# First version of a raw-Bass kernel for the four-layer residual GNN: edge network, online segment softmax by scans, one-hot scatter matmuls and node updates, synchronised by hand

A Trainium2 kernel in raw Bass, reviewed for correctness before it was run.

## The reference

~~~python
import numpy as np
import jax
import jax.numpy as jnp
def _softmax(x, axis=-1):
    return jax.nn.softmax(x, axis=axis)
def _gelu(x):
    return jax.nn.gelu(x, approximate=True)
def _silu(x):
    return jax.nn.silu(x)
def _sigmoid(x):
    return jax.nn.sigmoid(x)
def _layernorm(x, axis=-1, eps=1e-05):
    m = jnp.mean(x, axis=axis, keepdims=True)
    v = jnp.var(x, axis=axis, keepdims=True)
    return (x - m) / jnp.sqrt(v + eps)
def _scatter_add(tgt, idx, src, axis=0):
    return tgt.at[idx].add(src)
def _segment_sum(src, seg, n):
    return jax.ops.segment_sum(src, seg, n)
kernel_name = 'mk_gnn_resnorm_d4_gnn_r32_36c5e9'
def setup_inputs(seed: int=0):
    np.random.seed(seed)
    _w = jnp.asarray
    def _rec_inputs():
        import jax
        import jax.numpy as jnp
        _gk = jax.random.key(seed)
        x = -0.0004402 + 1 * jax.random.normal(jax.random.fold_in(_gk, 1), (3125, 16), jnp.float32)
        _s = jax.random.randint(jax.random.fold_in(_gk, 2), (50000,), 0, 3125, jnp.int32)
        _d = jax.random.randint(jax.random.fold_in(_gk, 3), (50000,), 0, 3125, jnp.int32)
        _loop = jnp.arange(3125, dtype=jnp.int32)
        src = jnp.concatenate([_s, _d, _loop])
        dst = jnp.concatenate([_d, _s, _loop])
        _o = jnp.argsort(dst, stable=True)
        src = src[_o]
        dst = dst[_o]
        edge_attr_16 = -3.57403e-05 + 0.999761 * jax.random.normal(jax.random.fold_in(_gk, 12), (103125, 16), jnp.float32)
        edge_attr_6 = jax.random.uniform(jax.random.fold_in(_gk, 13), (103125, 6), jnp.float32, 0.0, 1)
        return (x, src, dst, edge_attr_16, edge_attr_6)
    x, src, dst, edge_attr_16, edge_attr_6 = _rec_inputs()
    def _L0_gnn_setup():
        import jax, jax.numpy as jnp
        import numpy as np
        N_NODES = 30000
        N_EDGES = 9375
        IN_FEATS = 16
        OUT_FEATS = 16
        EDGE_DIM = 16
        key = jax.random.key(seed)
        ks = jax.random.split(key, 8)
        feat = jax.random.normal(ks[0], (N_NODES, IN_FEATS), dtype=jnp.float32)
        efeat = jax.random.normal(ks[1], (N_EDGES, EDGE_DIM), dtype=jnp.float32)
        W_msg = jax.random.normal(ks[2], (EDGE_DIM, IN_FEATS * OUT_FEATS), dtype=jnp.float32) * 0.1
        b_msg = jnp.zeros((IN_FEATS * OUT_FEATS,), dtype=jnp.float32)
        W_attn = jax.random.normal(ks[3], (EDGE_DIM, IN_FEATS * OUT_FEATS), dtype=jnp.float32) * 0.1
        b_attn = jnp.zeros((IN_FEATS * OUT_FEATS,), dtype=jnp.float32)
        src = jax.random.randint(ks[4], (N_EDGES,), 0, N_NODES, dtype=jnp.int32)
        dst = jax.random.randint(ks[5], (N_EDGES,), 0, N_NODES, dtype=jnp.int32)
        return {'feat': feat, 'efeat': efeat, 'W_msg': W_msg, 'b_msg': b_msg, 'W_attn': W_attn, 'b_attn': b_attn, 'src': src, 'dst': dst}
    _L0_gnn_all = _L0_gnn_setup()
    _L0_gnn_in = {k: v for k, v in _L0_gnn_all.items() if k in ('W_msg', 'b_msg', 'W_attn', 'b_attn')}
    del _L0_gnn_all
    def _L1_gnn_setup():
        import jax, jax.numpy as jnp
        import numpy as np
        LATENT = 16
        KDIM = 128
        EDIM = 6
        DEPTH = 4
        N_NODES = 50000
        N_EDGES = 25000
        def _kernel_net(edge_attr, kW1, kb1, kW2, kb2, kW3, kb3):
            h = jax.nn.gelu(edge_attr @ kW1 + kb1)
            h = jax.nn.gelu(h @ kW2 + kb2)
            return h @ kW3 + kb3
        key = jax.random.key(seed)
        ks = jax.random.split(key, 12)
        inp = {'nodes': jax.random.normal(ks[0], (N_NODES, LATENT), dtype=jnp.float32), 'edge_index': jax.random.randint(ks[1], (2, N_EDGES), 0, N_NODES, dtype=jnp.int64), 'edge_attr': jax.random.uniform(ks[2], (N_EDGES, EDIM), dtype=jnp.float32), 'kW1': jax.random.normal(ks[3], (EDIM, KDIM), dtype=jnp.float32) / np.sqrt(EDIM), 'kb1': jnp.zeros((KDIM,), dtype=jnp.float32), 'kW2': jax.random.normal(ks[4], (KDIM, KDIM), dtype=jnp.float32) / np.sqrt(KDIM), 'kb2': jnp.zeros((KDIM,), dtype=jnp.float32), 'kW3': jax.random.normal(ks[5], (KDIM, LATENT * LATENT), dtype=jnp.float32) / np.sqrt(KDIM), 'kb3': jnp.zeros((LATENT * LATENT,), dtype=jnp.float32), 'root_W': jax.random.normal(ks[6], (DEPTH, LATENT, LATENT), dtype=jnp.float32) / np.sqrt(LATENT), 'root_b': jnp.zeros((DEPTH, LATENT), dtype=jnp.float32)}
        return inp
    _L1_gnn_all = _L1_gnn_setup()
    _L1_gnn_in = {k: v for k, v in _L1_gnn_all.items() if k in ('kW1', 'kb1', 'kW2', 'kb2', 'kW3', 'kb3', 'root_W', 'root_b')}
    del _L1_gnn_all
    def _L2_gnn_setup():
        import jax, jax.numpy as jnp
        import numpy as np
        N_NODES = 6250
        N_EDGES = 100000
        F_IN = 16
        N_CLASSES = 16
        def _gin_conv(x, src, dst, eps, wa, ba, wb, bb, n_nodes):
            agg = jax.ops.segment_sum(x[src], dst, num_segments=n_nodes)
            h = (1.0 + eps) * x + agg
            h = jax.nn.relu(h @ wa + ba) @ wb + bb
            return h
        key = jax.random.key(seed)
        ks = jax.random.split(key, 8)
        s = 1.0 / np.sqrt(F_IN)
        return {'x': jax.random.normal(ks[0], (N_NODES, F_IN), dtype=jnp.float32), 'edge_index': jax.random.randint(ks[1], (2, N_EDGES), 0, N_NODES, dtype=jnp.int32), 'eps1': jnp.zeros((), dtype=jnp.float32), 'w1a': jax.random.normal(ks[2], (F_IN, 16), dtype=jnp.float32) * s, 'b1a': jnp.zeros((16,), dtype=jnp.float32), 'w1b': jax.random.normal(ks[3], (16, 16), dtype=jnp.float32) * 0.25, 'b1b': jnp.zeros((16,), dtype=jnp.float32), 'eps2': jnp.zeros((), dtype=jnp.float32), 'w2a': jax.random.normal(ks[4], (16, N_CLASSES), dtype=jnp.float32) * 0.25, 'b2a': jnp.zeros((N_CLASSES,), dtype=jnp.float32), 'w2b': jax.random.normal(ks[5], (N_CLASSES, N_CLASSES), dtype=jnp.float32) * 0.25, 'b2b': jnp.zeros((N_CLASSES,), dtype=jnp.float32)}
    _L2_gnn_all = _L2_gnn_setup()
    _L2_gnn_in = {k: v for k, v in _L2_gnn_all.items() if k in ('eps1', 'w1a', 'b1a', 'w1b', 'b1b', 'eps2', 'w2a', 'b2a', 'w2b', 'b2b')}
    del _L2_gnn_all
    def _L3_gnn_setup():
        import jax, jax.numpy as jnp
        import numpy as np
        N_NODES = 3125
        N_EDGES = 50000
        IN_DIM = 16
        OUT_DIM = 16
        E_DIM = 6
        EDGE_H = 64
        BN_EPS = 1e-05
        key = jax.random.key(seed)
        ks = jax.random.split(key, 8)
        h = jax.random.normal(ks[0], (N_NODES, IN_DIM), dtype=jnp.float32)
        efeat = jax.random.normal(ks[1], (N_EDGES, E_DIM), dtype=jnp.float32)
        src = jax.random.randint(ks[2], (N_EDGES,), 0, N_NODES, dtype=jnp.int32)
        dst = jax.random.randint(ks[3], (N_EDGES,), 0, N_NODES, dtype=jnp.int32)
        W1 = jax.random.normal(ks[4], (E_DIM, EDGE_H), dtype=jnp.float32) * 0.1
        b1 = jnp.zeros((EDGE_H,), dtype=jnp.float32)
        W2 = jax.random.normal(ks[5], (EDGE_H, IN_DIM * OUT_DIM), dtype=jnp.float32) * 0.1
        b2 = jnp.zeros((IN_DIM * OUT_DIM,), dtype=jnp.float32)
        bias = jnp.zeros((OUT_DIM,), dtype=jnp.float32)
        gamma = jnp.ones((OUT_DIM,), dtype=jnp.float32)
        beta = jnp.zeros((OUT_DIM,), dtype=jnp.float32)
        return {'h': h, 'efeat': efeat, 'src': src, 'dst': dst, 'W1': W1, 'b1': b1, 'W2': W2, 'b2': b2, 'bias': bias, 'gamma': gamma, 'beta': beta}
    _L3_gnn_all = _L3_gnn_setup()
    _L3_gnn_in = {k: v for k, v in _L3_gnn_all.items() if k in ('W1', 'b1', 'W2', 'b2', 'bias', 'gamma', 'beta')}
    del _L3_gnn_all
    return {'x': x, 'src': src, 'dst': dst, 'edge_attr_16': edge_attr_16, 'edge_attr_6': edge_attr_6, 'L0_gnn_W_msg': _L0_gnn_in['W_msg'], 'L0_gnn_b_msg': _L0_gnn_in['b_msg'], 'L0_gnn_W_attn': _L0_gnn_in['W_attn'], 'L0_gnn_b_attn': _L0_gnn_in['b_attn'], 'L1_gnn_kW1': _L1_gnn_in['kW1'], 'L1_gnn_kb1': _L1_gnn_in['kb1'], 'L1_gnn_kW2': _L1_gnn_in['kW2'], 'L1_gnn_kb2': _L1_gnn_in['kb2'], 'L1_gnn_kW3': _L1_gnn_in['kW3'], 'L1_gnn_kb3': _L1_gnn_in['kb3'], 'L1_gnn_root_W': _L1_gnn_in['root_W'], 'L1_gnn_root_b': _L1_gnn_in['root_b'], 'L2_gnn_eps1': _L2_gnn_in['eps1'], 'L2_gnn_w1a': _L2_gnn_in['w1a'], 'L2_gnn_b1a': _L2_gnn_in['b1a'], 'L2_gnn_w1b': _L2_gnn_in['w1b'], 'L2_gnn_b1b': _L2_gnn_in['b1b'], 'L2_gnn_eps2': _L2_gnn_in['eps2'], 'L2_gnn_w2a': _L2_gnn_in['w2a'], 'L2_gnn_b2a': _L2_gnn_in['b2a'], 'L2_gnn_w2b': _L2_gnn_in['w2b'], 'L2_gnn_b2b': _L2_gnn_in['b2b'], 'L3_gnn_W1': _L3_gnn_in['W1'], 'L3_gnn_b1': _L3_gnn_in['b1'], 'L3_gnn_W2': _L3_gnn_in['W2'], 'L3_gnn_b2': _L3_gnn_in['b2'], 'L3_gnn_bias': _L3_gnn_in['bias'], 'L3_gnn_gamma': _L3_gnn_in['gamma'], 'L3_gnn_beta': _L3_gnn_in['beta']}
def reference(x, src, dst, edge_attr_16, edge_attr_6, L0_gnn_W_msg, L0_gnn_b_msg, L0_gnn_W_attn, L0_gnn_b_attn, L1_gnn_kW1, L1_gnn_kb1, L1_gnn_kW2, L1_gnn_kb2, L1_gnn_kW3, L1_gnn_kb3, L1_gnn_root_W, L1_gnn_root_b, L2_gnn_eps1, L2_gnn_w1a, L2_gnn_b1a, L2_gnn_w1b, L2_gnn_b1b, L2_gnn_eps2, L2_gnn_w2a, L2_gnn_b2a, L2_gnn_w2b, L2_gnn_b2b, L3_gnn_W1, L3_gnn_b1, L3_gnn_W2, L3_gnn_b2, L3_gnn_bias, L3_gnn_gamma, L3_gnn_beta):
    import jax
    import jax.numpy as jnp
    def _L0_gnn_ref(feat, efeat, W_msg, b_msg, W_attn, b_attn, src, dst):
        import jax, jax.numpy as jnp
        import numpy as np
        N_NODES = 30000
        N_EDGES = 9375
        IN_FEATS = 16
        OUT_FEATS = 16
        EDGE_DIM = 16
        N, in_f = feat.shape
        E = efeat.shape[0]
        w_m = (efeat @ W_msg + b_msg).reshape(E, in_f, -1)
        w_a = (efeat @ W_attn + b_attn).reshape(E, in_f, -1)
        h_src = feat[src][:, :, None]
        e1 = w_m * h_src
        e2 = w_a * h_src
        seg_max = jax.ops.segment_max(e2, dst, num_segments=N)
        ex = jnp.exp(e2 - seg_max[dst])
        denom = jax.ops.segment_sum(ex, dst, num_segments=N)
        attn = ex / denom[dst]
        ft = jax.ops.segment_sum(e1 * attn, dst, num_segments=N)
        return ft.sum(axis=1)
    def _L1_gnn_ref(nodes, edge_attr, kW1, kb1, kW2, kb2, kW3, kb3, root_W, root_b, edge_index):
        import jax, jax.numpy as jnp
        import numpy as np
        LATENT = 16
        KDIM = 128
        EDIM = 6
        DEPTH = 4
        N_NODES = 50000
        N_EDGES = 25000
        def _kernel_net(edge_attr, kW1, kb1, kW2, kb2, kW3, kb3):
            h = jax.nn.gelu(edge_attr @ kW1 + kb1)
            h = jax.nn.gelu(h @ kW2 + kb2)
            return h @ kW3 + kb3
        src, dst = (edge_index[0], edge_index[1])
        n = nodes.shape[0]
        w = _kernel_net(edge_attr, kW1, kb1, kW2, kb2, kW3, kb3).reshape(-1, LATENT, LATENT)
        deg = jax.ops.segment_sum(jnp.ones((src.shape[0],), nodes.dtype), dst, num_segments=n)
        inv_deg = jnp.where(deg > 0, 1.0 / jnp.maximum(deg, 1.0), 0.0)[:, None]
        for i in range(DEPTH):
            msg = jnp.einsum('ei,eio->eo', nodes[src], w)
            agg = jax.ops.segment_sum(msg, dst, num_segments=n)
            agg = agg * inv_deg
            nodes = jax.nn.gelu(agg + nodes @ root_W[i] + root_b[i])
        return nodes
    def _L2_gnn_ref(x, edge_index, eps1, w1a, b1a, w1b, b1b, eps2, w2a, b2a, w2b, b2b):
        import jax, jax.numpy as jnp
        import numpy as np
        N_NODES = 6250
        N_EDGES = 100000
        F_IN = 16
        N_CLASSES = 16
        def _gin_conv(x, src, dst, eps, wa, ba, wb, bb, n_nodes):
            agg = jax.ops.segment_sum(x[src], dst, num_segments=n_nodes)
            h = (1.0 + eps) * x + agg
            h = jax.nn.relu(h @ wa + ba) @ wb + bb
            return h
        src, dst = (edge_index[0], edge_index[1])
        n = x.shape[0]
        h = jax.nn.relu(_gin_conv(x, src, dst, eps1, w1a, b1a, w1b, b1b, n))
        h = _gin_conv(h, src, dst, eps2, w2a, b2a, w2b, b2b, n)
        return jax.nn.log_softmax(h, axis=1)
    def _L3_gnn_ref(h, efeat, src, dst, W1, b1, W2, b2, bias, gamma, beta):
        import jax, jax.numpy as jnp
        import numpy as np
        N_NODES = 3125
        N_EDGES = 50000
        IN_DIM = 16
        OUT_DIM = 16
        E_DIM = 6
        EDGE_H = 64
        BN_EPS = 1e-05
        E = efeat.shape[0]
        N = h.shape[0]
        w = jax.nn.relu(efeat @ W1 + b1) @ W2 + b2
        w = w.reshape(E, IN_DIM, OUT_DIM)
        msg = jnp.einsum('ei,eio->eo', h[src], w)
        agg = jax.ops.segment_sum(msg, dst, num_segments=N)
        deg = jax.ops.segment_sum(jnp.ones((E,), h.dtype), dst, num_segments=N)
        out = agg / jnp.maximum(deg, 1.0)[:, None] + bias
        r = jax.nn.relu(out)
        mean = jnp.mean(r, axis=0)
        var = jnp.mean((r - mean) ** 2, axis=0)
        return (r - mean) * jax.lax.rsqrt(var + BN_EPS) * gamma + beta
    edge_index = jnp.stack([src, dst])
    x = _layernorm(x + _L0_gnn_ref(x, edge_attr_16, L0_gnn_W_msg, L0_gnn_b_msg, L0_gnn_W_attn, L0_gnn_b_attn, src, dst), axis=-1)
    x = _layernorm(x + _L1_gnn_ref(x, edge_attr_6, L1_gnn_kW1, L1_gnn_kb1, L1_gnn_kW2, L1_gnn_kb2, L1_gnn_kW3, L1_gnn_kb3, L1_gnn_root_W, L1_gnn_root_b, edge_index), axis=-1)
    x = _layernorm(x + _L2_gnn_ref(x, edge_index, L2_gnn_eps1, L2_gnn_w1a, L2_gnn_b1a, L2_gnn_w1b, L2_gnn_b1b, L2_gnn_eps2, L2_gnn_w2a, L2_gnn_b2a, L2_gnn_w2b, L2_gnn_b2b), axis=-1)
    x = _layernorm(x + _L3_gnn_ref(x, edge_attr_6, src, dst, L3_gnn_W1, L3_gnn_b1, L3_gnn_W2, L3_gnn_b2, L3_gnn_bias, L3_gnn_gamma, L3_gnn_beta), axis=-1)
    return x
_drawn_inputs = setup_inputs
def setup_inputs(seed=0):
    import zlib
    import numpy as np
    out = dict(_drawn_inputs(seed))
    spreads = {'L0_gnn_b_msg': (0.0, 0.1),
     'L0_gnn_b_attn': (0.0, 0.1),
     'L1_gnn_kb1': (0.0, 0.1),
     'L1_gnn_kb2': (0.0, 0.1),
     'L1_gnn_kb3': (0.0, 0.1),
     'L1_gnn_root_b': (0.0, 0.1),
     'L2_gnn_b1a': (0.0, 0.761),
     'L2_gnn_b1b': (0.0, 0.548),
     'L2_gnn_b2a': (0.0, 2.0),
     'L2_gnn_b2b': (0.0, 0.8),
     'L3_gnn_b1': (0.0, 0.1),
     'L3_gnn_b2': (0.0, 0.1),
     'L3_gnn_bias': (0.0, 0.1),
     'L3_gnn_gamma': (1.0, 0.2),
     'L3_gnn_beta': (0.0, 0.1)}
    factors = {}
    for name, (base, spread) in spreads.items():
        noise = np.random.default_rng([zlib.crc32(name.encode()), seed]).standard_normal(out[name].shape)
        drawn = base * np.exp(spread * noise) if base else spread * noise
        out[name] = jnp.asarray(drawn.astype(out[name].dtype))
    for name, factor in factors.items():
        out[name] = (out[name] * factor).astype(out[name].dtype)
    return out
~~~

## The kernel

A first version; none has passed the check yet.

The kernel runs all four graph layers on one core over dst-sorted edges, in 202 chunks of 512. The L1 edge network's hidden activations are computed once and stored to DRAM. Layer 0 gets its per-destination softmax from running max and sum scans that reset where a segment starts. Aggregation multiplies a low-part one-hot matrix by messages spread over the high part of dst, accumulating in one PSUM bank. Every engine follows the same `pipeline` helper, with monotone counting semaphores and double-buffered slots.

~~~python
import concourse.bass as bass
from concourse import mybir
from contextlib import ExitStack
N = 3125
E = 103125
F = 16
P = 128
HI = -(-N // P)
NF = HI * F
NPAD = HI * P
CH = 512
TPC = CH // P
C = 2 * (-(-E // (2 * CH)))
T = C * TPC
EP = C * CH
W = F * F
HALF = W // 2
KD = 128
EH = 64
D16, D6 = 16, 6
DEPTH = 4
LN_EPS = 1e-5
BN_EPS = 1e-5
NEG = -3.0e38
PHASES = 1 + DEPTH + 2 + 1
L0, L1, L2, L3 = 0, 1, 1 + DEPTH, 3 + DEPTH
W_ROOT, W_1A, W_1B, W_2A, W_2B, NWM = 0, 4, 5, 6, 7, 8
B_ROOT, B_1A, B_1B, B_2A, B_2B, B_BIAS, B_GAMMA, B_BETA, NBR = 0, 4, 5, 6, 7, 8, 9, 10, 11
K_ID, K_IOTA, K_SEL, K_VALID, NK = 0, P, 2 * P, 2 * P + F, 2 * P + F + HI
def pipeline(eng, stages, lead=2):
    for c in range(lead):
        for stage, lag in stages:
            if c >= lag:
                stage(c - lag, (c - lag) % 2, (c - lag) // 2)
    with eng.Fori(0, (C - lead) // 2) as i:
        for j in range(2):
            for stage, lag in stages:
                at = lead + j - lag
                stage(i * 2 + at, at % 2, i + at // 2)
    last = max(lag for _, lag in stages)
    for c in range(C, C + last):
        for stage, lag in stages:
            if c - lag < C:
                stage(c - lag, (c - lag) % 2, (c - lag) // 2)
def gnn_resnorm(nc, x, src_t, dst_t, dst_next_t, dst_row, dst_prev_row, ef16, ef6, w_attn, w_msg,
                kw1, kw2, kb2, kw3, kb3, l3w1, l3w2, node_w, node_b, eps, consts, out):
    f32, bf16, i32 = mybir.dt.float32, mybir.dt.bfloat16, mybir.dt.int32
    ALU, ACT, X = mybir.AluOpType, mybir.ActivationFunctionType, mybir.AxisListType.X
    v, s, g, te = nc.vector, nc.scalar, nc.gpsimd, nc.tensor
    tables = [x] + [nc.dram_tensor(f"node_table_{p}", (NPAD, F), f32, kind="Internal").ap()
                    for p in range(1, PHASES)]
    start_d = nc.dram_tensor("start_mask", (EP,), f32, kind="Internal").ap()
    h2_d = nc.dram_tensor("edge_hidden", (C, P, CH), f32, kind="Internal").ap()
    ctx = ExitStack()
    with ctx:
        def sb(name, shape, dt=f32):
            return ctx.enter_context(nc.sbuf_tensor(name, shape, dt))
        def sem(name):
            return ctx.enter_context(nc.semaphore(name))
        def sems(name, n):
            return [sem(f"{name}_{k}") for k in range(n)]
        src_sb = sb("src_sb", [P, T], i32)
        dlo = sb("dlo", [P, T])
        is_end = sb("is_end", [P, T])
        ohi = sb("ohi", [P, T, HI], bf16)
        con = sb("con", [P, NK])
        ident, iota = con[:, K_ID:K_ID + P], con[:, K_IOTA:K_IOTA + P]
        sel, valid = con[:, K_SEL:K_SEL + F], con[:, K_VALID:K_VALID + HI]
        nw = sb("nw", [P, NWM, P])
        nb = sb("nb", [P, NBR, F])
        eps_sb = sb("eps_sb", [P, 2])
        zer = sb("zer", [P, CH])
        ones = sb("ones", [P, P])
        wa_sb = sb("wa_sb", [D16 + 1, W])
        wm_sb = sb("wm_sb", [D16 + 1, W])
        kw1_sb = sb("kw1_sb", [D6 + 1, KD])
        kw2_sb = sb("kw2_sb", [P, KD])
        kb2_sb = sb("kb2_sb", [P, 1])
        kw3_sb = sb("kw3_sb", [P, W])
        l3w1_sb = sb("l3w1_sb", [D6 + 1, EH])
        l3w2_sb = sb("l3w2_sb", [EH + 1, W])
        kb3_rows = sb("kb3_rows", [P, W], bf16)
        ones_rows = sb("ones_rows", [P, P], bf16)
        xn = sb("xn", [P, CH])
        nodes = sb("nodes", [P, CH])
        zt_sb = sb("zt_sb", [P, CH])
        t1 = sb("t1", [P, CH])
        t2 = sb("t2", [P, CH])
        st = sb("st", [P, 6, HI])
        fs = sb("fs", [P, 4, F])
        inv_deg = sb("inv_deg", [P, HI])
        inv_deg1 = sb("inv_deg1", [P, HI])
        idx = sb("idx", [P, 2, TPC], i32)
        xg = sb("xg", [P, 2, TPC * F])
        mv = sb("mv", [P, 2, TPC, NF + HI])
        oh = sb("oh", [P, 2, TPC * P])
        msg = sb("msg", [P, TPC, F])
        arena = sb("arena", [P, 23 * 2 * CH + 2])
        def area(k, n=2 * CH):
            return arena[:, k * 2 * CH:k * 2 * CH + n]
        dst_i = area(0, T).bitcast(i32)
        nxt_i = area(1, T).bitcast(i32)
        row_i = area(2, T).bitcast(i32)
        prv_i = area(3, T).bitcast(i32)
        dhi_i = area(4, T).bitcast(i32)
        dhi = area(5, T)
        start = area(6, T)
        kb3_f = area(7, W)
        kb3_r = area(8, W)
        kb3_h = area(9, W // 2).bitcast(bf16)
        kb3_m = area(10, W // 2).bitcast(bf16)
        e6 = [arena[0:D6 + 1, (15 + k) * 1024:(15 + k) * 1024 + CH] for k in range(2)]
        h1 = [area(11 + k, CH) for k in range(2)]
        h2 = [area(13 + k, CH) for k in range(2)]
        e16 = [arena[0:D16 + 1, k * CH:(k + 1) * CH] for k in range(2)]
        neg = [area(1, CH), arena[:, 3 * CH:4 * CH]]
        xr = [area(2), area(3)]
        e2, u = area(4), area(5)
        e1 = [area(6), area(7)]
        dd = [area(8), area(9)]
        rel = area(10)
        aa, bb = [area(11), area(12)], [area(13), area(14)]
        be, rr = area(15), area(16)
        ss, qq = area(17), area(18)
        res = area(19)
        xe = [arena[:, (21 + k) * 2 * CH + 2:(22 + k) * 2 * CH + 2] for k in range(2)]
        mm = arena[:, 20 * 2 * CH:20 * 2 * CH + 2 * (CH + 1)].rearrange("p (h n) -> p h n", h=2)
        carry = sb("carry", [P, 4])
        hb = [area(k, CH) for k in range(4)]
        prod = area(4)
        h3 = [arena[0:EH + 1, (5 + k) * 2 * CH:(5 + k) * 2 * CH + CH] for k in range(2)]
        m6 = [arena[0:D6 + 1, (7 + k) * 2 * CH:(7 + k) * 2 * CH + CH] for k in range(2)]
        psum = ctx.enter_context(nc.psum_tensor("psum", [P, 8 * CH], f32))
        def bank(k, n=CH):
            return psum[:, k * CH:k * CH + n]
        ps_x, ps_wa, ps_wm = bank(0, 2 * CH), bank(2, 2 * CH), bank(4, 2 * CH)
        ps_msg = bank(6, TPC * F)
        ps_w = [bank(0, 2 * CH), bank(2, 2 * CH)]
        ps_t, ps_o = bank(4), bank(5)
        ps_h3 = [bank(4), bank(5)]
        ps_agg = bank(7)
        loaded = sem("loaded")
        edges_loaded = sem("edges_loaded")
        consts_made = sem("consts_made")
        start_made = sem("start_made")
        start_stored = sem("start_stored")
        setup_chain = sem("setup_chain")
        setup_done = sem("setup_done")
        n_e6 = sems("n_e6_loaded", 2)
        n_e6_free = sem("n_e6_free")
        n_h1ps, n_h1, n_h2ps, n_h2 = sem("n_h1ps"), sem("n_h1"), sem("n_h2ps"), sem("n_h2")
        n_h1ps_free, n_h1_free = sem("n_h1ps_free"), sem("n_h1_free")
        n_stored = sems("n_h2_stored", 2)
        idx_ready = sem("idx_ready")
        xg_loaded = sems("xg_loaded", 2)
        xg_free = sem("xg_free")
        mv_ready = sem("mv_ready")
        mv_free = sem("mv_free")
        agg_ready = sem("agg_ready")
        a_e16 = sems("a_e16_loaded", 2)
        a_neg = sems("a_neg_loaded", 2)
        a_e16_free, a_neg_free = sem("a_e16_free"), sem("a_neg_free")
        a_w, a_w_free = sem("a_w_ready"), sem("a_w_free")
        a_xe, a_xe_free = sem("a_xe_ready"), sem("a_xe_free")
        a_x = sem("a_x_ready")
        a_xr, a_xr_free = sem("a_xr_ready"), sem("a_xr_free")
        a_d, a_d_free = sem("a_d_ready"), sem("a_d_free")
        a_ab, a_ab_free = sem("a_ab_ready"), sem("a_ab_free")
        a_act = sem("a_act_chain")
        a_res = sem("a_res_ready")
        a_msg, a_msg_free = sem("a_msg_ready"), sem("a_msg_free")
        a_chain_a, a_chain_b, a_chain_c = sem("a_chain_front"), sem("a_chain_sums"), sem("a_chain_spread")
        hb_loaded = sems("hb_loaded", 2)
        hb_free = sem("hb_free")
        m6_loaded = sems("m6_loaded", 2)
        m6_free = sem("m6_free")
        h3ps_ready, h3ps_free = sem("h3ps_ready"), sem("h3ps_free")
        h3_ready, h3_free = sem("h3_ready"), sem("h3_free")
        bias_rows = sem("bias_rows")
        w_ready = sem("w_ready")
        w_free = sem("w_free")
        m_chain = sem("message_chain")
        z_ready, zt_ready, zt_copied, dense_ready = sem("z_ready"), sem("zt_ready"), sem("zt_copied"), sem("dense_ready")
        col_in, col_out = sem("col_in"), sem("col_out")
        act_in, act_out = sem("act_in"), sem("act_out")
        node_chain = sem("node_chain")
        nodes_ready = sem("nodes_ready")
        table_stored = sem("table_stored")
        out_stored = sem("out_stored")
        N_LOADS = 14
        block = ctx.enter_context(nc.Block())
        @block.sync
        def _(sp):
            for dst_ap, src_ap in ((dst_i, dst_t), (nxt_i, dst_next_t), (row_i, dst_row),
                                   (prv_i, dst_prev_row), (src_sb[:, :], src_t)):
                sp.dma_start(dst_ap, src_ap).then_inc(edges_loaded, 16)
            sp.dma_start(kw1_sb[:, :], kw1).then_inc(loaded, 16)
            sp.dma_start(kw2_sb[:, :], kw2).then_inc(loaded, 16)
            sp.dma_start(kb2_sb[:, :], kb2).then_inc(loaded, 16)
            sp.dma_start(con[:, :], consts).then_inc(loaded, 16)
            sp.dma_start(kw3_sb[:, :], kw3).then_inc(loaded, 16)
            sp.dma_start(kb3_f, kb3.partition_broadcast(P)).then_inc(loaded, 16)
            sp.dma_start(wa_sb[:, :], w_attn).then_inc(loaded, 16)
            sp.dma_start(wm_sb[:, :], w_msg).then_inc(loaded, 16)
            sp.dma_start(l3w1_sb[:, :], l3w1).then_inc(loaded, 16)
            sp.dma_start(l3w2_sb[:, :], l3w2).then_inc(loaded, 16)
            sp.dma_start(nw[:, :, :], node_w).then_inc(loaded, 16)
            sp.dma_start(nb[:, :, :], node_b).then_inc(loaded, 16)
            sp.dma_start(eps_sb[:, :], eps).then_inc(loaded, 16)
            sp.wait_ge(consts_made, 1)
            sp.dma_start(xn[:, 0:(HI - 1) * F].rearrange("p (h f) -> p h f", f=F),
                         x[0:(HI - 1) * P, :].rearrange("(h p) f -> p h f", p=P)).then_inc(loaded, 16)
            sp.dma_start(xn[0:N - (HI - 1) * P, (HI - 1) * F:NF], x[(HI - 1) * P:N, :]).then_inc(loaded, 16)
            sp.wait_ge(start_made, 1)
            sp.dma_start(start_d.rearrange("(p t) -> p t", p=P), start).then_inc(start_stored, 16)
            def load_e6(c, b, r):
                sp.wait_ge(n_e6_free, c + 1)
                sp.dma_start(e6[b], ef6[:, bass.ds(c * CH, CH)]).then_inc(n_e6[b], 16)
            def store_h2(c, b, r):
                sp.wait_ge(n_h2, c + 1)
                sp.dma_start(h2_d[bass.ds(c, 1), :, :].rearrange("o p n -> (o p) n"), h2[b]).then_inc(n_stored[b], 16)
            pipeline(sp, [(load_e6, 0), (store_h2, 2)])
            sp.wait_ge(setup_done, 1)
            sp.wait_ge(start_stored, 16)
            for b in range(2):
                sp.wait_ge(n_stored[b], 16 * (C // 2))
            def load_l0(c, b, r):
                sp.wait_ge(a_e16_free, c + 1)
                sp.dma_start(e16[b], ef16[:, bass.ds(c * CH, CH)]).then_inc(a_e16[b], 16)
                sp.wait_ge(a_neg_free, c + 1)
                sp.dma_start(neg[b], start_d[bass.ds(c * CH, CH)].partition_broadcast(P)).then_inc(a_neg[b], 16)
            pipeline(sp, [(load_l0, 0)])
            for p in range(1, PHASES):
                sp.wait_ge(nodes_ready, p)
                sp.dma_start(tables[p].rearrange("(h p) f -> p h f", p=P),
                             nodes[:, 0:NF].rearrange("p (h f) -> p h f", f=F)).then_inc(table_stored, 16)
                if p < L2:
                    def load_hidden(c, b, r, p=p):
                        sp.wait_ge(hb_free, c + (p - 1) * C + 1)
                        sp.dma_start(hb[b], h2_d[bass.ds(c, 1), :, :].rearrange("o p n -> (o p) n"))\
                          .then_inc(hb_loaded[b], 16)
                    pipeline(sp, [(load_hidden, 0)])
                if p == L3:
                    def load_m6(c, b, r):
                        sp.wait_ge(m6_free, c + 1)
                        sp.dma_start(m6[b], ef6[:, bass.ds(c * CH, CH)]).then_inc(m6_loaded[b], 16)
                    pipeline(sp, [(load_m6, 0)])
            sp.wait_ge(nodes_ready, PHASES)
            sp.dma_start(out[0:(HI - 1) * P, :].rearrange("(h p) f -> p h f", p=P),
                         nodes[:, 0:(HI - 1) * F].rearrange("p (h f) -> p h f", f=F)).then_inc(out_stored, 16)
            sp.dma_start(out[(HI - 1) * P:N, :], nodes[0:N - (HI - 1) * P, (HI - 1) * F:NF]).then_inc(out_stored, 16)
            sp.wait_ge(out_stored, 32)
        @block.gpsimd
        def _(pool):
            pool.wait_ge(edges_loaded, 16 * 5)
            pool.wait_ge(setup_done, 1)
            for p in range(PHASES):
                if p:
                    pool.wait_ge(table_stored, 16 * p)
                def gather(c, b, r, p=p):
                    if p:
                        pool.wait_ge(xg_free, c + (p - 1) * C + 1)
                    elif not (isinstance(c, int) and c < 2):
                        pool.wait_ge(a_xe, c - 1)
                    pool.nop(nofuse=True)
                    g.tensor_copy(idx[:, b, :], src_sb[:, bass.ds(c * TPC, TPC)]).then_inc(idx_ready, 1)
                    pool.wait_ge(idx_ready, c + p * C + 1)
                    pool.nop(nofuse=True)
                    for k in range(TPC):
                        pool.indirect_dma_start(
                            xg[:, b, k * F:(k + 1) * F], None, tables[p],
                            bass.IndirectOffsetOnAxis(ap=idx[:, b, k:k + 1], axis=0)).then_inc(xg_loaded[b], 16)
                def expand(c, b, r):
                    pool.wait_ge(xg_loaded[b], (r + 1) * (16 * TPC))
                    pool.wait_ge(a_xe_free, c + 1)
                    pool.nop(nofuse=True)
                    g.tensor_copy(xe[b].rearrange("p (k i o) -> p k i o", i=F, o=F),
                                  xg[:, b, :].rearrange("p (k i) -> p k i", i=F).unsqueeze(3).broadcast_to([P, TPC, F, F]))\
                     .then_inc(a_xe, 1)
                pipeline(pool, [(gather, 0)] if p else [(gather, 0), (expand, 1)])
        @block.scalar
        def _(act):
            act.sem_inc(n_h1ps_free, 2)
            act.sem_inc(a_d_free, 2)
            act.sem_inc(h3ps_free, 2)
            act.wait_ge(loaded, 16 * (N_LOADS + 1))
            def gelu1(c, b, r):
                act.wait_ge(n_h1ps, c + 1)
                act.wait_ge(n_h1_free, c + 1)
                s.activation(h1[b], bank(b), ACT.Gelu_apprx_tanh).then_inc(n_h1, 1)
            def gelu2(c, b, r):
                act.wait_ge(n_h2ps, c + 1)
                if isinstance(c, int) and c < 2:
                    pass
                else:
                    act.wait_ge(n_stored[b], r * 16)
                s.activation(h2[b], bank(2 + b), ACT.Gelu_apprx_tanh, bias=kb2_sb[:, 0:1]).then_inc(n_h2, 1)
            pipeline(act, [(gelu1, 0), (gelu2, 1)])
            for b in range(2):
                act.wait_ge(n_stored[b], 16 * (C // 2))
            def copy_x(c, b, r):
                act.wait_ge(a_x, c + 1)
                act.wait_ge(a_xr_free, c + 1)
                s.copy(xr[b], ps_x).then_inc(a_xr, 1)
            def exps(c, b, r):
                act.wait_ge(a_d, c + 1)
                act.wait_ge(a_ab_free, c + 1)
                if not (isinstance(c, int) and c < 1):
                    act.wait_ge(a_ab, c)
                s.activation(rel, dd[b], ACT.Relu).then_inc(a_act, 1)
                act.wait_ge(a_act, c * 3 + 1)
                s.activation(bb[b], rel, ACT.Exp, scale=-1.0).then_inc(a_act, 1)
                act.wait_ge(a_act, c * 3 + 2)
                s.activation(rel, dd[b], ACT.Relu, scale=-1.0).then_inc(a_act, 1)
                act.wait_ge(a_act, c * 3 + 3)
                s.activation(aa[b], rel, ACT.Exp, scale=-1.0).then_inc(a_ab, 1)
            pipeline(act, [(copy_x, 0), (exps, 1)])
            n_copy = n_fn = 0
            def copy_zt():
                nonlocal n_copy
                n_copy += 1
                act.wait_ge(zt_ready, n_copy)
                s.copy(zt_sb[:, :], ps_t).then_inc(zt_copied, 1)
            def fn(dst_ap, src_ap, func):
                nonlocal n_fn
                n_fn += 1
                act.wait_ge(act_in, n_fn)
                s.activation(dst_ap, src_ap, func).then_inc(act_out, 1)
            fn(st[:, 3, :], st[:, 2, :], ACT.Sqrt)
            for i in range(DEPTH):
                copy_zt()
                fn(nodes[:, 0:NF], t1[:, 0:NF], ACT.Gelu_apprx_tanh)
            fn(st[:, 3, :], st[:, 2, :], ACT.Sqrt)
            for i in range(4):
                copy_zt()
            fn(t2[:, 0:NF], t1[:, 0:NF], ACT.Exp)
            fn(st[:, 3, :], st[:, 2, :], ACT.Ln)
            fn(st[:, 3, :], st[:, 2, :], ACT.Sqrt)
            act.wait_ge(nodes_ready, L3)
            def relu3(c, b, r):
                act.wait_ge(h3ps_ready, c + 1)
                act.wait_ge(h3_free, c + 1)
                s.activation(h3[b][0:EH, :], ps_h3[b][0:EH, :], ACT.Relu).then_inc(h3_ready, 1)
            pipeline(act, [(relu3, 0)])
            fn(fs[:, 3, :], fs[:, 2, :], ACT.Sqrt)
            fn(st[:, 3, :], st[:, 2, :], ACT.Sqrt)
        @block.tensor
        def _(pe):
            pe.sem_inc(n_e6_free, 2)
            pe.sem_inc(n_h1_free, 2)
            pe.sem_inc(a_e16_free, 2)
            pe.sem_inc(a_xe_free, 2)
            pe.sem_inc(m6_free, 2)
            pe.sem_inc(h3_free, 2)
            pe.sem_inc(hb_free, 2)
            pe.sem_inc(mv_free, 2)
            pe.wait_ge(loaded, 16 * (N_LOADS + 1))
            pe.wait_ge(consts_made, 2)
            def first(c, b, r):
                pe.wait_ge(n_e6[b], r * 16 + 16)
                pe.wait_ge(n_h1ps_free, c + 1)
                te.matmul(bank(b), kw1_sb[:, :], e6[b], start=True, stop=True).then_inc(n_h1ps, 1)
            def second(c, b, r):
                pe.wait_ge(n_h1, c + 1)
                pe.sem_inc(n_e6_free, 1)
                pe.sem_inc(n_h1ps_free, 1)
                if not (isinstance(c, int) and c < 2):
                    pe.wait_ge(n_h2, c - 1)
                te.matmul(bank(2 + b), kw2_sb[:, :], h1[b], start=True, stop=True).then_inc(n_h2ps, 1)
            def third(c, b, r):
                pe.wait_ge(n_h2, c + 1)
                pe.sem_inc(n_h1_free, 1)
            pipeline(pe, [(first, 0), (second, 1), (third, 2)])
            def zero_agg():
                te.matmul(ps_agg[:, 0:NF + HI], ones[:, :], zer[:, 0:NF + HI], start=True, stop=False, skip_group_check=True)
            def project(c, b, r):
                pe.wait_ge(a_e16[b], r * 16 + 16)
                pe.wait_ge(a_w_free, c + 1)
                for h in range(2):
                    te.matmul(ps_wa[:, h * CH:(h + 1) * CH], wa_sb[:, h * HALF:(h + 1) * HALF], e16[b], start=True, stop=True)
                for h in range(2):
                    last = te.matmul(ps_wm[:, h * CH:(h + 1) * CH], wm_sb[:, h * HALF:(h + 1) * HALF], e16[b], start=True, stop=True)
                last.then_inc(a_w, 1)
                pe.wait_ge(a_xe, c + 1)
                if not (isinstance(c, int) and c < 1):
                    pe.wait_ge(a_xr, c)
                for h in range(2):
                    for k in range(TPC):
                        last = te.transpose(ps_x[:, h * CH + k * P:h * CH + (k + 1) * P],
                                            xe[b][:, k * W + h * HALF:k * W + (h + 1) * HALF], ident)
                last.then_inc(a_x, 1)
                pe.wait_ge(a_x, c + 1)
                pe.sem_inc(a_e16_free, 1)
                pe.sem_inc(a_xe_free, 1)
            def reduce_i(c, b, r):
                pe.wait_ge(a_res, c + 1)
                pe.wait_ge(a_msg_free, c + 1)
                for k in range(TPC):
                    for h in range(2):
                        last = te.matmul(ps_msg[:, k * F:(k + 1) * F], res[:, h * CH + k * P:h * CH + (k + 1) * P], sel,
                                         start=(h == 0), stop=(h == 1))
                last.then_inc(a_msg, 1)
            def scatter_of(p, cols):
                def scatter(c, b, r):
                    pe.wait_ge(mv_ready, c + p * C + 1)
                    for k in range(TPC):
                        last = te.matmul(ps_agg[:, 0:cols], oh[:, b, k * P:(k + 1) * P], mv[:, b, k, 0:cols],
                                         start=False, stop=False, skip_group_check=True)
                    last.then_inc(mv_free, 1)
                return scatter
            def end_agg(p):
                te.matmul(ps_agg[:, 0:NF + HI], ones[:, :], zer[:, 0:NF + HI], start=False, stop=True,
                          skip_group_check=True).then_inc(agg_ready, 1)
            pe.wait_ge(n_h2, C)
            zero_agg()
            pipeline(pe, [(project, 0), (reduce_i, 2), (scatter_of(L0, NF + HI), 3)], lead=4)
            end_agg(L0)
            n_dense = 0
            def dense(wi):
                nonlocal n_dense
                n_dense += 1
                pe.wait_ge(z_ready, n_dense)
                for q in range(4):
                    last = te.transpose(ps_t[:, q * P:(q + 1) * P], nodes[:, q * P:(q + 1) * P], ident)
                last.then_inc(zt_ready, 1)
                pe.wait_ge(zt_copied, n_dense)
                for q in range(4):
                    last = te.matmul(ps_o[:, q * P:(q + 1) * P], zt_sb[:, q * P:(q + 1) * P], nw[:, wi, :], start=True, stop=True)
                last.then_inc(dense_ready, 1)
            for p in range(1, PHASES):
                pe.wait_ge(nodes_ready, p)
                zero_agg()
                stages = []
                if p < L2:
                    def weights(c, b, r, p=p, wp=p - 1):
                        pe.wait_ge(hb_loaded[b], (r + (p - 1) * (C // 2) + 1) * 16)
                        pe.wait_ge(w_free, c + wp * C + 1)
                        for k in range(TPC):
                            o = ps_w[b][:, k * W:(k + 1) * W]
                            te.matmul(o, hb[b][:, k * P:(k + 1) * P], kw3_sb[:, :], start=True, stop=False)
                            last = te.matmul(o, ones_rows[:, :], kb3_rows[:, :], start=False, stop=True)
                        last.then_inc(w_ready, 1)
                        pe.wait_ge(w_ready, c + wp * C + 1)
                        pe.sem_inc(hb_free, 1)
                    stages = [(weights, 0)]
                if p == L3:
                    def hidden3(c, b, r):
                        pe.wait_ge(m6_loaded[b], r * 16 + 16)
                        pe.wait_ge(h3ps_free, c + 1)
                        te.matmul(ps_h3[b][0:EH, :], l3w1_sb[:, :], m6[b], start=True, stop=True).then_inc(h3ps_ready, 1)
                    def weights3(c, b, r):
                        pe.wait_ge(h3_ready, c + 1)
                        pe.sem_inc(m6_free, 1)
                        pe.sem_inc(h3ps_free, 1)
                        pe.wait_ge(w_free, c + DEPTH * C + 1)
                        for k in range(TPC):
                            last = te.matmul(ps_w[b][:, k * W:(k + 1) * W], h3[b][:, k * P:(k + 1) * P], l3w2_sb[:, :],
                                             start=True, stop=True)
                        last.then_inc(w_ready, 1)
                        pe.wait_ge(w_ready, c + DEPTH * C + 1)
                        pe.sem_inc(h3_free, 1)
                    pe.wait_ge(bias_rows, 1)
                    stages = [(hidden3, 0), (weights3, 1)]
                pipeline(pe, stages + [(scatter_of(p, NF), 2)])
                end_agg(p)
                if p < L2:
                    dense(W_ROOT + p - 1)
                elif p == L2:
                    dense(W_1A)
                    dense(W_1B)
                elif p == L2 + 1:
                    dense(W_2A)
                    dense(W_2B)
                else:
                    for k in range(2):
                        pe.wait_ge(col_in, k + 1)
                        te.matmul(ps_o[:, 0:NF], ones[:, :], t1[:, 0:NF], start=True, stop=True).then_inc(col_out, 1)
        @block.vector
        def _(dve):
            dve.sem_inc(a_neg_free, 2)
            dve.sem_inc(a_w_free, 1)
            dve.sem_inc(a_xr_free, 2)
            dve.sem_inc(a_ab_free, 2)
            dve.sem_inc(a_msg_free, 1)
            dve.sem_inc(xg_free, 2)
            dve.sem_inc(w_free, 2)
            def linker(chain, base):
                n = [0]
                def done(op, wait=True):
                    n[0] += 1
                    op.then_inc(chain, 1)
                    if wait:
                        dve.wait_ge(chain, base + n[0])
                return done
            done = linker(setup_chain, 0)
            v.memset(xn[:, :], 0.0).then_inc(consts_made, 1)
            done(v.memset(nodes[:, :], 0.0), False)
            done(v.memset(zer[:, :], 0.0), False)
            done(v.memset(ones[:, :], 1.0), False)
            done(v.memset(kb3_rows[:, :], 0.0), False)
            done(v.memset(ones_rows[:, :], 0.0), False)
            done(v.memset(carry[:, :], 0.0), False)
            done(v.memset(st[:, :, :], 0.0))
            dve.wait_ge(loaded, 16 * (N_LOADS + 1))
            done(v.tensor_copy(kb3_h, kb3_f))
            done(v.tensor_tensor(kb3_r, kb3_f, kb3_h, ALU.subtract))
            done(v.tensor_copy(kb3_m, kb3_r))
            done(v.tensor_tensor(kb3_r, kb3_r, kb3_m, ALU.subtract))
            for row, part in ((0, kb3_h), (32, kb3_m), (64, kb3_r)):
                done(v.tensor_copy(kb3_rows[row:row + 1, :], part[row:row + 1, :]))
                done(v.memset(ones_rows[row:row + 1, :], 1.0))
            dve.sem_inc(consts_made, 1)
            dve.wait_ge(edges_loaded, 16 * 5)
            done(v.tensor_tensor(start, row_i, prv_i, ALU.not_equal))
            v.tensor_scalar(start, start, NEG, None, ALU.mult).then_inc(start_made, 1)
            done(v.tensor_tensor(is_end[:, :], dst_i, nxt_i, ALU.not_equal))
            done(v.tensor_scalar(dhi_i, dst_i, 7, None, ALU.arith_shift_right))
            done(v.tensor_copy(dhi, dhi_i))
            done(v.tensor_scalar(dhi_i, dst_i, P - 1, None, ALU.bitwise_and))
            done(v.tensor_copy(dlo[:, :], dhi_i))
            done(v.tensor_tensor(ohi[:, :, :], iota[:, 0:HI].unsqueeze(1).broadcast_to([P, T, HI]),
                                 dhi.unsqueeze(2).broadcast_to([P, T, HI]), ALU.is_equal))
            dve.wait_ge(start_stored, 16)
            for b in range(2):
                dve.wait_ge(n_stored[b], 16 * (C // 2))
            done(v.memset(mm[:, :, 0:1], 0.0))
            dve.sem_inc(setup_done, 1)
            def spread(c, b, p, done, m_ap):
                dve.wait_ge(mv_free, c + p * C + 1)
                hot = ohi[:, bass.ds(c * TPC, TPC), :]
                done(v.tensor_tensor(mv[:, b, :, 0:NF].rearrange("p k (h f) -> p k h f", f=F),
                                     m_ap.unsqueeze(2).broadcast_to([P, TPC, HI, F]),
                                     hot.unsqueeze(3).broadcast_to([P, TPC, HI, F]), ALU.mult), False)
                if p == L0:
                    done(v.tensor_copy(mv[:, b, :, NF:NF + HI], hot), False)
                done(v.tensor_tensor(oh[:, b, :].rearrange("p (k n) -> p k n", k=TPC),
                                     iota.unsqueeze(1).broadcast_to([P, TPC, P]),
                                     dlo[:, bass.ds(c * TPC, TPC)].unsqueeze(2).broadcast_to([P, TPC, P]), ALU.is_equal))
                dve.sem_inc(mv_ready, 1)
            KA, KB, KC = 7, 6, 4
            def front(c, b, r):
                done = linker(a_chain_a, c * KA)
                dve.wait_ge(a_w, c + 1)
                dve.wait_ge(a_xr, c + 1)
                done(v.tensor_tensor(e2, ps_wa, xr[b], ALU.mult), False)
                done(v.tensor_tensor(e1[b], ps_wm, xr[b], ALU.mult))
                dve.sem_inc(a_w_free, 1)
                dve.sem_inc(a_xr_free, 1)
                dve.wait_ge(a_neg[b], r * 16 + 16)
                for h in range(2):
                    done(v.tensor_tensor_scan(mm[:, h, 1:CH + 1], neg[b], e2[:, h * CH:(h + 1) * CH],
                                              mm[:, h, 0:1], ALU.add, ALU.max), h == 1)
                done(v.tensor_tensor(u.rearrange("p (h n) -> p h n", h=2), mm[:, :, 0:CH],
                                     neg[b].unsqueeze(1).broadcast_to([P, 2, CH]), ALU.add))
                dve.sem_inc(a_neg_free, 1)
                dve.wait_ge(a_d_free, c + 1)
                done(v.tensor_tensor(dd[b], u, e2, ALU.subtract), False)
                done(v.tensor_copy(mm[:, :, 0:1], mm[:, :, CH:CH + 1]))
                dve.sem_inc(a_d, 1)
            def sums(c, b, r):
                done = linker(a_chain_b, c * KB)
                dve.wait_ge(a_ab, c + 1)
                dve.sem_inc(a_d_free, 1)
                if not (isinstance(c, int) and c < 1):
                    dve.wait_ge(a_msg, c)
                for h in range(2):
                    done(v.tensor_tensor_scan(ss[:, h * CH:(h + 1) * CH], aa[b][:, h * CH:(h + 1) * CH], bb[b][:, h * CH:(h + 1) * CH],
                                              carry[:, h:h + 1], ALU.mult, ALU.add), False)
                done(v.tensor_tensor(be, bb[b], e1[b], ALU.mult))
                for h in range(2):
                    done(v.tensor_tensor_scan(qq[:, h * CH:(h + 1) * CH], aa[b][:, h * CH:(h + 1) * CH], be[:, h * CH:(h + 1) * CH],
                                              carry[:, 2 + h:3 + h], ALU.mult, ALU.add), False)
                done(v.reciprocal(rr, ss))
                dve.sem_inc(a_ab_free, 1)
                for k, src_ap in ((0, ss), (2, qq)):
                    v.tensor_copy(carry[:, k:k + 2].unsqueeze(2), src_ap.rearrange("p (h n) -> p h n", h=2)[:, :, CH - 1:CH])
                v.tensor_tensor(res, qq, rr, ALU.mult).then_inc(a_res, 1)
                dve.wait_ge(a_res, c + 1)
            def emit(c, b, r):
                done = linker(a_chain_c, c * KC)
                dve.wait_ge(a_msg, c + 1)
                done(v.tensor_tensor(msg[:, :, :], ps_msg.rearrange("p (k f) -> p k f", f=F),
                                     is_end[:, bass.ds(c * TPC, TPC)].unsqueeze(2).broadcast_to([P, TPC, F]), ALU.mult))
                dve.sem_inc(a_msg_free, 1)
                spread(c, b, L0, done, msg[:, :, :])
            pipeline(dve, [(front, 0), (emit, 3), (sums, 1)], lead=4)
            done = linker(node_chain, 0)
            n_z = n_fn = n_col = 0
            def blocks(ap):
                return ap.rearrange("p (h f) -> p h f", f=F)
            def over_f(ap):
                return ap.unsqueeze(2).broadcast_to([P, HI, F])
            def over_h(ap):
                return ap.unsqueeze(1).broadcast_to([P, HI, F])
            N1, N2, ND = blocks(t1[:, 0:NF]), blocks(t2[:, 0:NF]), blocks(nodes[:, 0:NF])
            XN, AGG, DENSE = blocks(xn[:, 0:NF]), blocks(ps_agg[:, 0:NF]), blocks(ps_o[:, 0:NF])
            def function():
                nonlocal n_fn
                n_fn += 1
                dve.sem_inc(act_in, 1)
                dve.wait_ge(act_out, n_fn)
            def dense():
                nonlocal n_z
                n_z += 1
                dve.sem_inc(z_ready, 1)
                dve.wait_ge(dense_ready, n_z)
            def layernorm():
                done(v.tensor_reduce(st[:, 0, :], N1, X, ALU.add))
                done(v.tensor_scalar(st[:, 1, :], st[:, 0, :], 1.0 / F, None, ALU.mult))
                done(v.tensor_tensor(N1, N1, over_f(st[:, 1, :]), ALU.subtract))
                done(v.tensor_tensor(N2, N1, N1, ALU.mult))
                done(v.tensor_reduce(st[:, 0, :], N2, X, ALU.add))
                done(v.tensor_scalar(st[:, 2, :], st[:, 0, :], 1.0 / F, LN_EPS, ALU.mult, ALU.add))
                function()
                done(v.reciprocal(st[:, 4, :], st[:, 3, :]))
                done(v.tensor_tensor(ND, N1, over_f(st[:, 4, :]), ALU.mult))
                done(v.tensor_copy(xn[:, 0:NF], nodes[:, 0:NF]))
            dve.wait_ge(agg_ready, 1)
            deg = ps_agg[:, NF:NF + HI]
            done(v.tensor_scalar(st[:, 0, :], deg, 1.0, None, ALU.max))
            done(v.reciprocal(inv_deg1[:, :], st[:, 0, :]))
            done(v.tensor_scalar(st[:, 1, :], deg, 0.0, None, ALU.is_gt))
            done(v.tensor_tensor(inv_deg[:, :], st[:, 1, :], inv_deg1[:, :], ALU.mult))
            done(v.tensor_tensor(N1, AGG, XN, ALU.add))
            layernorm()
            dve.sem_inc(nodes_ready, 1)
            base = 0
            for p in range(1, PHASES):
                if p == L3:
                    for b in range(2):
                        done(v.memset(arena[EH:EH + 1, (5 + b) * 2 * CH:(5 + b) * 2 * CH + CH], 1.0))
                    dve.sem_inc(bias_rows, 1)
                KM = 4 if p not in (L2, L2 + 1) else 2
                wp = p - 1 if p < L2 else DEPTH
                def message(c, b, r, p=p, KM=KM, wp=wp, base=base):
                    done = linker(m_chain, c * KM + base)
                    dve.wait_ge(xg_loaded[b], (r + p * (C // 2) + 1) * (16 * TPC))
                    rows = xg[:, b, :].rearrange("p (k f) -> p k f", f=F)
                    if p in (L2, L2 + 1):
                        spread(c, b, p, done, rows)
                        dve.sem_inc(xg_free, 1)
                        return
                    dve.wait_ge(w_ready, c + wp * C + 1)
                    done(v.tensor_tensor(prod.rearrange("p (k i o) -> p k i o", i=F, o=F),
                                         ps_w[b].rearrange("p (k i o) -> p k i o", i=F, o=F),
                                         rows.unsqueeze(3).broadcast_to([P, TPC, F, F]), ALU.mult))
                    dve.sem_inc(w_free, 1)
                    dve.sem_inc(xg_free, 1)
                    done(v.tensor_reduce(msg[:, :, :], prod.rearrange("p (k i o) -> p k o i", i=F, o=F), X, ALU.add))
                    spread(c, b, p, done, msg[:, :, :])
                pipeline(dve, [(message, 0)])
                base += KM * C
                dve.wait_ge(agg_ready, p + 1)
                if p < L2:
                    done(v.tensor_tensor(N1, AGG, over_f(inv_deg[:, :]), ALU.mult))
                    dense()
                    done(v.tensor_tensor(N1, N1, DENSE, ALU.add))
                    done(v.tensor_tensor(N1, N1, over_h(nb[:, B_ROOT + p - 1, :]), ALU.add))
                    function()
                    if p == L2 - 1:
                        done(v.tensor_tensor(N1, XN, ND, ALU.add))
                        layernorm()
                elif p < L3:
                    q = p - L2
                    done(v.tensor_scalar(st[:, 0, 0:1], eps_sb[:, q:q + 1], 1.0, None, ALU.add))
                    done(v.tensor_scalar(t1[:, 0:NF], nodes[:, 0:NF], st[:, 0, 0:1], None, ALU.mult))
                    done(v.tensor_tensor(ND, N1, AGG, ALU.add))
                    dense()
                    done(v.tensor_tensor(N1, DENSE, over_h(nb[:, B_1A + 2 * q, :]), ALU.add))
                    done(v.tensor_scalar(nodes[:, 0:NF], t1[:, 0:NF], 0.0, None, ALU.max))
                    dense()
                    done(v.tensor_tensor(N1, DENSE, over_h(nb[:, B_1B + 2 * q, :]), ALU.add))
                    if q == 0:
                        done(v.tensor_scalar(nodes[:, 0:NF], t1[:, 0:NF], 0.0, None, ALU.max))
                    else:
                        done(v.tensor_reduce(st[:, 0, :], N1, X, ALU.max))
                        done(v.tensor_tensor(N1, N1, over_f(st[:, 0, :]), ALU.subtract))
                        function()
                        done(v.tensor_reduce(st[:, 2, :], N2, X, ALU.add))
                        function()
                        done(v.tensor_tensor(N1, N1, over_f(st[:, 3, :]), ALU.subtract))
                        done(v.tensor_tensor(N1, N1, XN, ALU.add))
                        layernorm()
                else:
                    done(v.tensor_tensor(N1, AGG, over_f(inv_deg1[:, :]), ALU.mult))
                    done(v.tensor_tensor(N1, N1, over_h(nb[:, B_BIAS, :]), ALU.add))
                    done(v.tensor_scalar(t1[:, 0:NF], t1[:, 0:NF], 0.0, None, ALU.max))
                    done(v.tensor_tensor(N1, N1, over_f(valid), ALU.mult))
                    for k in range(2):
                        dve.sem_inc(col_in, 1)
                        dve.wait_ge(col_out, k + 1)
                        done(v.tensor_reduce(fs[:, 0, :], ps_o[:, 0:NF].rearrange("p (h f) -> p f h", f=F), X, ALU.add))
                        if k == 0:
                            done(v.tensor_scalar(fs[:, 1, :], fs[:, 0, :], 1.0 / N, None, ALU.mult))
                            done(v.tensor_tensor(ND, N1, over_h(fs[:, 1, :]), ALU.subtract))
                            done(v.tensor_tensor(N2, ND, over_f(valid), ALU.mult))
                            done(v.tensor_tensor(N1, N2, N2, ALU.mult))
                    done(v.tensor_scalar(fs[:, 2, :], fs[:, 0, :], 1.0 / N, BN_EPS, ALU.mult, ALU.add))
                    function()
                    done(v.reciprocal(fs[:, 1, :], fs[:, 3, :]))
                    done(v.tensor_tensor(fs[:, 0, :], fs[:, 1, :], nb[:, B_GAMMA, :], ALU.mult))
                    done(v.tensor_tensor(N1, ND, over_h(fs[:, 0, :]), ALU.mult))
                    done(v.tensor_tensor(N1, N1, over_h(nb[:, B_BETA, :]), ALU.add))
                    done(v.tensor_tensor(N1, N1, XN, ALU.add))
                    layernorm()
                dve.sem_inc(nodes_ready, 1)
_OUT = ((N, F), 'float32')
def kernel(**inputs):
    import numpy as np
    import concourse.bacc as bacc
    from concourse.bass_utils import run_bass_kernel_spmd as run
    a = {k: np.asarray(val) for k, val in inputs.items()}
    def tiles(row):
        return np.ascontiguousarray(row.reshape(T, P).T)
    def with_bias(w, b):
        return np.concatenate([w, b[None, :]], axis=0)
    def padded(attr):
        d = attr.shape[1]
        o = np.zeros((d + 1, EP), np.float32)
        o[:d, :E] = attr.T
        o[d] = 1.0
        return o
    src = np.zeros(EP, np.int32)
    src[:E] = a['src']
    dst = np.full(EP, NPAD, np.int32)
    dst[:E] = a['dst']
    nxt = np.full(EP, -1, np.int32)
    nxt[:-1] = dst[1:]
    prv = np.full(EP, -1, np.int32)
    prv[1:] = dst[:-1]
    mats = list(a['L1_gnn_root_W']) + [a[f'L2_gnn_{k}'] for k in ('w1a', 'w1b', 'w2a', 'w2b')]
    node_w = np.zeros((P, NWM, P), np.float32)
    for n, m in enumerate(mats):
        for q in range(P // F):
            node_w[q * F:(q + 1) * F, n, q * F:(q + 1) * F] = m
    rows = list(a['L1_gnn_root_b']) + [a[f'L2_gnn_{k}'] for k in ('b1a', 'b1b', 'b2a', 'b2b')] + \
        [a[f'L3_gnn_{k}'] for k in ('bias', 'gamma', 'beta')]
    node_b = np.ascontiguousarray(np.broadcast_to(np.stack(rows), (P, NBR, F)))
    eps = np.ascontiguousarray(np.broadcast_to(np.stack([a['L2_gnn_eps1'], a['L2_gnn_eps2']]), (P, 2)))
    consts = np.zeros((P, NK), np.float32)
    consts[:, K_ID:K_ID + P] = np.eye(P)
    consts[:, K_IOTA:K_IOTA + P] = np.arange(P)
    consts[np.arange(P), K_SEL + np.arange(P) % F] = 1.0
    consts[:, K_VALID:K_VALID + HI] = (np.arange(HI)[None, :] * P + np.arange(P)[:, None]) < N
    data = {
        'x': a['x'], 'src_t': tiles(src), 'dst_t': tiles(dst), 'dst_next_t': tiles(nxt),
        'dst_row': dst.reshape(P, T), 'dst_prev_row': prv.reshape(P, T),
        'ef16': padded(a['edge_attr_16']), 'ef6': padded(a['edge_attr_6']),
        'w_attn': with_bias(a['L0_gnn_W_attn'], a['L0_gnn_b_attn']),
        'w_msg': with_bias(a['L0_gnn_W_msg'], a['L0_gnn_b_msg']),
        'kw1': with_bias(a['L1_gnn_kW1'], a['L1_gnn_kb1']),
        'kw2': a['L1_gnn_kW2'], 'kb2': a['L1_gnn_kb2'].reshape(KD, 1),
        'kw3': a['L1_gnn_kW3'], 'kb3': a['L1_gnn_kb3'],
        'l3w1': with_bias(a['L3_gnn_W1'], a['L3_gnn_b1']),
        'l3w2': with_bias(a['L3_gnn_W2'], a['L3_gnn_b2']),
        'node_w': node_w, 'node_b': node_b, 'eps': eps, 'consts': consts,
    }
    nc = bacc.Bacc("TRN2", target_bir_lowering=False, num_devices=1)
    arrays, args = {}, []
    for name, val in data.items():
        val = np.ascontiguousarray(val)
        arrays[f"in_{name}"] = val
        args.append(nc.dram_tensor(f"in_{name}", val.shape, mybir.dt.from_np(val.dtype), kind="ExternalInput").ap())
    out = nc.dram_tensor("out_nodes", _OUT[0], mybir.dt.from_np(np.dtype(_OUT[1])), kind="ExternalOutput").ap()
    gnn_resnorm(nc, *args, out)
    r = run(nc, [arrays], core_ids=[0])
    return r.results[0]["out_nodes"]
~~~

## The check

The check is the build for the chip, then a run in the instruction-level simulator with its race detector on. The run must end, and the outputs must be finite and agree with the reference within bounds. The ways it can end:

A. it passes
B. a data race: two accesses to the same memory (SBUF, PSUM or DRAM) that nothing orders, a PSUM bank conflict among them
C. a semaphore race: a wait that different increments can meet, or an increment or clear that is not ordered with a wait and can change what the wait sees
D. deadlock or hang: instructions wait on each other for ever, whether the build finds the cycle, the simulator stops, or the run times out
E. NaN or inf turns up in an output or on the way
F. wrong values: finite, but they differ from the reference by more than the check allows
G. a read of memory that was never written or still holds another tile's data, or an access out of bounds
H. the build refuses the kernel: no space, an operand or instruction that the hardware rules do not allow, or a check of the builder such as low-precision accumulation
I. the chip stops the program with an error

## The review, before the run

**Space.** SBUF comes to about 184 KiB per partition (arena 92, `ohi` 39, `mv` 13). That fits the roughly 208 KiB the Trainium skill's SBUF page gives as usable. PSUM is exactly 8 banks. About 75 semaphores are used.

**Loop helper.** C=202. Leads 2 and 4 are even, and `at % 2` and `i + at//2` match c%2 and c//2. Prologue, loop and epilogue visit each stage once per chunk. Guards such as `c < 2` skip only trivial waits; a lag-1 stage at c=1 waits for 0.

**Setup.** `loaded` gets 13 DMAs plus two for `xn`, which is 15 = N_LOADS+1. The first setup wait needs 7 increments and there are 7. Areas 0–10 (setup) do not meet 11–16 (edge network). `setup_done` follows `start_stored` and both `n_stored` totals, so later reuse of areas 0–16 is ordered.

**Edge network.** `first(c)` needs `second(c-2)`. `gelu1(c)` needs `third(c-2)`. `gelu2(c)` needs the store of c-2. No cycle. `n_h1ps_free` is incremented by both ACT and PE, but PE's first increment follows `n_h1`, hence ACT's initial 2.

**Layer 0 cycle check, iteration n.**
- `front(n)` needs project(n), copy_x(n) and sums(n-2).
- `emit(n-3)` needs reduce_i(n-3) and scatter(n-5).
- `sums(n-1)` waits for reduce_i(n-2), which needs `a_msg_free` from emit(n-3). DVE runs emit before sums, so this closes.
- `scatter(n-3)` needs emit(n-3).

**Chain counts.** Front has 7 increments, sums 6, emit 4, and message 4 or 2. These match KA, KB, KC and KM.

**Single buffers.** `res` is protected by `dve.wait_ge(a_msg, c)`. `rel` is protected by `a_act` and `a_ab`. `e2`, `u`, `mm` and `be` stay on DVE with completed waits.

**PSUM.** ps_x, ps_wa, ps_wm, ps_msg and ps_agg occupy distinct banks, the first four each with a wait for its reader before the next chunk's PE write. `start=True` for a later k clears bits over the whole bank, as the skill's PSUM page describes, but earlier groups there are already finished. Bank 7 starts only in `zero_agg`, and `nodes_ready` orders that after DVE's reads.

**Gather.** Each chunk posts 64 on `xg_loaded[b]`. The next chunk in that slot waits for `a_xe` or `xg_free`, so no two chunks share a count. `idx` is rewritten only after its DMAs landed. At p=1 the initial `xg_free` of 2 orders nothing, but `table_stored` does. The largest count is 8·101·64 = 51,712.

**Phases 1–7.** The offsets `p*C`, `wp*C` and `(p-1)*C` follow the running totals; L3 uses DEPTH·C for w. The ACT function list matches DVE's calls: Sqrt, four Gelu, Sqrt, Exp, Ln, Sqrt, then two Sqrt. `nodes` is rewritten only after gathers that followed its table store.

**Uninitialised data.** `nodes` columns 400–511 are memset before the transposes. Row 64 of `h3` is set before `bias_rows`. `t1` and `t2` are read only where written.

**Values.** At a segment start dd ≈ -3e38, so aa=exp(-3e38)=0 and bb=1, all finite. Padding edges have dst 3200, dhi=25, and match no one-hot column. `inv_deg`, both GIN layers, log-softmax and batch-norm masking agree with the reference. The bf16 split of kb3 in three parts keeps fp32 accuracy.

**Least trust.** In `sums`, the two carry copies are plain `v.tensor_copy(carry[:, k:k+2]...` with no increment of their own. The next scan relies on `dve.wait_ge(a_res, c + 1)`, attached to the later `res` multiply. VectorE is a strict FIFO, so completion of `res` covers the copies; a checker that tracked each instruction alone would object. Second are the builder forms: `partition_broadcast` on a dynamic slice, mixed fp32/bf16 accumulation, and the large semaphore counts.

No suspicion survives as a concrete fault.

A 0.61, B 0.09, C 0.05, D 0.06, E 0.02, F 0.05, G 0.02, H 0.09, I 0.01

Forecast: A

## The result

The version passed the check.

## Why

No earlier try is shown and no run leaves a part out. The single pass settles that the whole meets this check; the reasons below come from the code. Every slip named is not run.

**Layer 0 across engines.** VectorE runs `pipeline(dve, [(front, 0), (emit, 3), (sums, 1)], lead=4)`. In trip n, `sums(n-1)` waits `dve.wait_ge(a_msg, c)`, so `reduce_i(n-2)` must be done. That matmul waits `pe.wait_ge(a_msg_free, c + 1)`. With one initial credit, this needs `emit(n-3)`, which stands earlier in the same VectorE trip. Had `sums` been listed before `emit`, trip 3 would stop: `sums(2)` would wait for `reduce_i(1)`, and that would wait for `emit(0)` behind `sums(2)`.

**Single buffers.** `res` is written again only after `a_msg` shows the previous `reduce_i` complete. `rel` is reused only after `act.wait_ge(a_ab, c)` and the `a_act` waits. `ps_x` is rewritten only after `pe.wait_ge(a_xr, c)`.

**Gathers.** Four DMAs bring `xg_loaded[b]` to 64 per chunk, and the consumer waits for the full `(r + p * (C // 2) + 1) * (16 * TPC)`. The next gather into the slot waits for `a_xe` or `xg_free`, which follow that wait. No other chunk's DMAs can fill the count. The same order protects `idx`. At the start of phase 1 the initial credits of `xg_free` order nothing; `pool.wait_ge(table_stored, 16 * p)` does.

**Running counts.** The chains add 7, 6 and 4 per chunk, as `KA, KB, KC = 7, 6, 4` says. Messages add 4, or 2 in L2, and `base += KM * C` carries the sum on. `w_free` and `w_ready` do not move in the two L2 phases, so L3 correctly uses `DEPTH * C`. Using `p - 1` there would demand credits that never come.

**Accumulation.** All scatters have `start=False`. `zero_agg` writes 425 columns of zeros with `start=True`, so every phase starts clean, and `pe.wait_ge(nodes_ready, p)` places it after VectorE's reads. Without that `start=True`, phase 1 would add onto layer 0's sums.

**Softmax scan.** `start` is 0 or 1 multiplied by `NEG = -3.0e38`. At a segment start `aa` becomes 0 and `bb` becomes 1, so the carried sum is dropped. With an infinite `NEG`, the product 0 × infinity would give NaN on every edge that does not start a segment. Only the last edge of a segment passes `is_end`; padding edges have high part 25, which matches none of the 25 columns.

**Reuse of the arena.** Setup uses areas 0 to 10 and the edge network 11 to 16. Layer 0 writes them only after `setup_done` or the full `n_stored` totals. In later phases the other engines' writes follow `nodes_ready`, which VectorE raises itself.

The pass also settles the forms the review doubted: the builder took `partition_broadcast` of a dynamic slice, an fp32 and a bf16 matmul in one accumulation group, and waits up to 51,712. It does not show how near the outputs lie to the bounds.

## On a chip

The Trainium skill's VectorE page names a known trn2 bug in which high-rate semaphore increments from one engine can deadlock another, and this code increments densely from several engines; nothing shown tests that. The ScalarE page measures `exp` up to 165 ULP off and gives `sqrt` a loose table budget; the accuracy of Exp, Sqrt, Ln and Gelu on a chip is not shown. No chip run is shown.

## The review in hindsight

The forecast of A was right. The deciding step was the layer 0 cycle check, which went through the stages with their lags and found "DVE runs emit before sums, so this closes". With the other order, the single credit on `a_msg_free` would stall the pipeline. The count of 64 per chunk and the remark that `table_stored`, not `xg_free`, orders phase 1 were also correct and closed the race questions about the gathers.

The place named for least trust held. The carry copies stand before the `res` multiply that `dve.wait_ge(a_res, c + 1)` covers. The next `sums` also comes after further VectorE work with its own waits: `front` in the steady loop, `emit` in the epilogue. All of this still rests on VectorE completing in order, which the checker accepted.

The cycle check did not write out an edge: on TensorE `reduce_i(n-2)` sits behind `project(n)`, so `sums(n-1)` also depends on `project(n)`. The edge is harmless, because `front(n)`, which stands before `sums(n-1)` in the same VectorE trip, already waits for `project(n)` through `a_w` and `a_xr`, but a full trace should include it.

## What to carry to other kernels

In a hand-synchronised pipeline with lagged stages, write out one steady trip per engine and follow each wait to its increment, including what stands before that increment in its own engine's order; the order of stages in a list can decide between progress and deadlock. For several DMAs on one semaphore, check that the wait is for the full total and that nothing else can raise the count meanwhile, as the skill's DMA page warns. For accumulation without a start flag, find the matmul that clears the whole region and what orders it after the last read.
